# A change to a kernel

A Trainium2 kernel in raw Bass. Each change is traced through the code before it is run; then its result is given, and at the end why.

## The reference

~~~python
import numpy as np
import jax
import jax.numpy as jnp
def _softmax(x, axis=-1):
    return jax.nn.softmax(x, axis=axis)
def _gelu(x):
    return jax.nn.gelu(x, approximate=True)
def _silu(x):
    return jax.nn.silu(x)
def _sigmoid(x):
    return jax.nn.sigmoid(x)
def _layernorm(x, axis=-1, eps=1e-05):
    m = jnp.mean(x, axis=axis, keepdims=True)
    v = jnp.var(x, axis=axis, keepdims=True)
    return (x - m) / jnp.sqrt(v + eps)
def _scatter_add(tgt, idx, src, axis=0):
    return tgt.at[idx].add(src)
def _segment_sum(src, seg, n):
    return jax.ops.segment_sum(src, seg, n)
kernel_name = 'mk_rec_standalone_d1_rec_r8_8dce69'
def setup_inputs(seed: int=0):
    np.random.seed(seed)
    _w = jnp.asarray
    def _rec_inputs():
        import jax
        import jax.numpy as jnp
        _rk = jax.random.key(seed)
        r_inputs = -0.000520686 + 1.00062 * jax.random.normal(jax.random.fold_in(_rk, 1), (512, 32, 32), jnp.float32)
        return r_inputs
    r_inputs = _rec_inputs()
    def _L0_rec_setup():
        import jax, jax.numpy as jnp
        import numpy as np
        B, N, K = (256, 32, 32)
        CIN_SIZE = [128, 128]
        key = jax.random.key(seed)
        k1, k2, k3 = jax.random.split(key, 3)
        inputs = jax.random.normal(k1, (B, N, K), dtype=jnp.float32)
        W0 = jax.random.normal(k2, (N * N, CIN_SIZE[0]), dtype=jnp.float32) * 0.04
        W1 = jax.random.normal(k3, (N * CIN_SIZE[0], CIN_SIZE[1]), dtype=jnp.float32) * 0.02
        return {'inputs': inputs, 'W0': W0, 'W1': W1}
    _L0_rec_all = _L0_rec_setup()
    _L0_rec_in = {k: v for k, v in _L0_rec_all.items() if k in ('W0', 'W1')}
    del _L0_rec_all
    return {'r_inputs': r_inputs, 'L0_rec_W0': _L0_rec_in['W0'], 'L0_rec_W1': _L0_rec_in['W1']}
def reference(r_inputs, L0_rec_W0, L0_rec_W1):
    import jax
    import jax.numpy as jnp
    def _L0_rec_ref(inputs, W0, W1):
        import jax, jax.numpy as jnp
        import numpy as np
        B, N, K = (256, 32, 32)
        CIN_SIZE = [128, 128]
        b, n, k = inputs.shape
        x = inputs
        res = []
        for W in (W0, W1):
            prev = x.shape[1]
            z = jnp.einsum('bhd,bmd->bhmd', inputs, x).reshape(b, n * prev, k)
            x = jnp.einsum('bpd,pj->bjd', z, W)
            res.append(x)
        out = jnp.sum(jnp.concatenate(res, axis=1), axis=-1)
        return out
    y = _L0_rec_ref(r_inputs, L0_rec_W0, L0_rec_W1)
    return y
_drawn_inputs = setup_inputs
def setup_inputs(seed=0):
    import zlib
    import numpy as np
    out = dict(_drawn_inputs(seed))
    spreads = {}
    factors = {}
    for name, (base, spread) in spreads.items():
        noise = np.random.default_rng([zlib.crc32(name.encode()), seed]).standard_normal(out[name].shape)
        drawn = base * np.exp(spread * noise) if base else spread * noise
        out[name] = jnp.asarray(drawn.astype(out[name].dtype))
    for name, factor in factors.items():
        out[name] = (out[name] * factor).astype(out[name].dtype)
    return out
~~~

## The kernel

This version passes the check below.

~~~python
from contextlib import ExitStack
import concourse.bass as bass
from concourse import mybir
F32 = mybir.dt.float32
ALU = mybir.AluOpType
ACT = mybir.ActivationFunctionType
P = 128
BATCH, FIELDS, DIMS, J = 512, 32, 32, 128
HALF, EIGHT, FOUR = FIELDS // 2, FIELDS // 4, FIELDS // 8
HALVES, BLOCKS, QUARTETS = 2, FIELDS // EIGHT, FIELDS // FOUR
GROUP_B = P // DIMS
QUAD = 4
OCT = 2 * QUAD
OCTS = BATCH // (OCT * GROUP_B)
X_PARTS = 4
PART_OCTS = OCTS // X_PARTS
Z_RING, XE_RING = 4, 3
CHUNKS = 2
CHUNK_OCTS = OCTS // CHUNKS
CHUNK_B = BATCH // CHUNKS
SIDE_B = CHUNK_B // 2
QUAD_B = QUAD * GROUP_B
EXTRA = FIELDS // 2
X_COLS = FIELDS + EXTRA
SLOT_GROUPS = 8
SLOTS_EACH = FIELDS // SLOT_GROUPS
GRAM_SLOTS = 8
PIECES = QUARTETS
EXTRA_ROUNDS = 2
NEAR, EXTRA_AT = 0, PIECES
FAR = EXTRA_AT + EXTRA_ROUNDS
ACROSS = FAR + PIECES
STAGED = ACROSS + PIECES
ACROSS_ORDER = (0, 1, 4, 5, 2, 3, 6, 7)
NATURAL1, NATURAL2 = PIECES, PIECES // 2
WARM = 6
HJ = FIELDS * J
BATCH_COLS = 64
CHUNK_G = CHUNK_OCTS * OCT
XB_PARTS = 2
PART_G = CHUNK_G // XB_PARTS
def mosaic4_kernel(nc, x_dims, w0_turned, w0_rows, w1, out):
    with ExitStack() as ctx:
        def sb(name, shape, dt=F32):
            return ctx.enter_context(nc.sbuf_tensor(name, shape, dt))
        def sem(name):
            return ctx.enter_context(nc.semaphore(name))
        x = sb("x", [P, CHUNK_G, FIELDS])
        xe = [sb(f"xe{r}", [P, OCT, X_COLS]) for r in range(XE_RING)]
        xb = sb("xb", [P, 2, CHUNK_G, FIELDS])
        z1 = [sb(f"z1_{r}", [P, OCT, P]) for r in range(Z_RING)]
        z2 = [sb(f"z2_{r}", [P, OCT, P]) for r in range(Z_RING)]
        t1 = sb("t1", [P, FIELDS, CHUNK_B])
        t2 = sb("t2", [P, HALF, CHUNK_B])
        te = sb("te", [P, FIELDS, SIDE_B])
        v1 = sb("v1", [P, FIELDS, J])
        v2 = sb("v2", [P, HALF, J])
        flip1 = sb("flip1", [P, FIELDS, J])
        flip2 = sb("flip2", [P, HALF, J])
        gram = flip2[:, :, :].rearrange("p s j -> p (s j)").rearrange("p (c k b) -> p c k b", c=2, k=GRAM_SLOTS)
        near_stage = t1[:, 0:2 * PIECES, :].rearrange("p (s h) n -> p s (h n)", s=PIECES)
        extra_stage = v2[:, 0:HALF // 2, :].rearrange("p (s h) n -> p s (h n)", s=EXTRA_ROUNDS)
        far_stage = te[:, :, :].rearrange("p (s h) n -> p s (h n)", s=PIECES)
        across_stage = flip2[:, :, :].rearrange("p (s h) n -> p s (h n)", s=PIECES // 2)
        across_flip_stage = flip1[:, 0:HALF, :].rearrange("p (s h) n -> p s (h n)", s=PIECES // 2)
        w1_sb = sb("w1_sb", [P, FIELDS, J])
        w0_sb = sb("w0_sb", [P, FIELDS, FIELDS])
        te_slots = w0_sb[:, :, :].rearrange("p v h -> p (v h)").rearrange("p (c k b) -> p c k b", c=2, k=SLOTS_EACH)
        w_rows_sb = sb("w_rows_sb", [P, GRAM_SLOTS, J])
        w_cross = sb("w_cross", [P, FIELDS, FIELDS])
        ve = w_cross[:, HALF:FIELDS, :].rearrange("p v h -> p (v h)").rearrange("p (k j) -> p k j", j=J)
        moved_e = w_cross[:, 0:HALF, :].rearrange("p v h -> p (v h)").rearrange("p (k j) -> p k j", j=J)
        w_cross_flip = sb("w_cross_flip", [P, BLOCKS, FIELDS, FOUR])
        w_half = sb("w_half", [P, HALVES, EIGHT, HALF])
        w_half_flip = sb("w_half_flip", [P, HALVES, HALF, EIGHT])
        w_pairs1 = sb("w_pairs1", [P, P])
        w_pairs2 = sb("w_pairs2", [P, P])
        w_extra = sb("w_extra", [P, 2, 2, QUARTETS])
        out_sb = sb("out_sb", [P, 2, CHUNK_B])
        t1_ps = [ctx.enter_context(nc.psum_tensor(f"t1_ps{k}", [P, 2, 512], F32)) for k in range(2)]
        side_ps = [ctx.enter_context(nc.psum_tensor(f"side_ps{k}", [P, 2, 512], F32)) for k in range(2)]
        banks = [ps[:, row, :] for ps in (t1_ps[0], side_ps[0], t1_ps[1], side_ps[1]) for row in range(2)]
        acc_ps = [side_ps[1][:, 1, :], side_ps[0][:, 1, :]]
        natural_ps = banks[:-1]
        d_row1 = nc.dram_tensor("d_row1", (P, FIELDS, J), F32, kind="Internal").ap()
        d_flip1 = nc.dram_tensor("d_flip1", (FIELDS, P, J), F32, kind="Internal").ap()
        d_row2 = nc.dram_tensor("d_row2", (P, HALF, J), F32, kind="Internal").ap()
        d_flip2 = nc.dram_tensor("d_flip2", (HALF, P, J), F32, kind="Internal").ap()
        d_square = nc.dram_tensor("d_square", (2, QUARTETS, FIELDS, J), F32, kind="Internal").ap()
        d_extra = nc.dram_tensor("d_extra", (EXTRA, FIELDS, J), F32, kind="Internal").ap()
        d_te = nc.dram_tensor("d_te", (2, X_COLS, FIELDS, SIDE_B), F32, kind="Internal").ap()
        w0_loaded = sem("w0_loaded")
        w1_loaded = [sem(f"w1_loaded{k}") for k in range(PIECES)]
        w_rows_loaded = sem("w_rows_loaded")
        x_loaded = [sem(f"x_loaded{n}") for n in range(X_PARTS)]
        zeros_made = sem("zeros_made")
        w_cross_cleared = sem("w_cross_cleared")
        xb_cleared = sem("xb_cleared")
        xb_loaded = [sem(f"xb_loaded{n}") for n in range(XB_PARTS)]
        w_cross_made = sem("w_cross_made")
        w_extra_made = sem("w_extra_made")
        w_cross_flip_made = sem("w_cross_flip_made")
        w_half_made = sem("w_half_made")
        w_pairs_made = sem("w_pairs_made")
        staged_done = sem("staged_done")
        staged_copied = sem("staged_copied")
        flips_cleared = sem("flips_cleared")
        near_stored = sem("near_stored")
        far_stored = sem("far_stored")
        extra_stored = sem("extra_stored")
        across_stored = sem("across_stored")
        across_flip_stored = sem("across_flip_stored")
        natural_done = sem("natural_done")
        ve_loaded = sem("ve_loaded")
        moved1_loaded = sem("moved1_loaded")
        moved2_loaded = sem("moved2_loaded")
        natural_added = sem("natural_added")
        v_added = sem("v_added")
        ve_added = sem("ve_added")
        z1_made = sem("z1_made")
        z2_made = sem("z2_made")
        t1_done = sem("t1_done")
        t2_done = sem("t2_done")
        te_done = sem("te_done")
        t1_copied = sem("t1_copied")
        t2_copied = sem("t2_copied")
        te_copied = sem("te_copied")
        te_stored = sem("te_stored")
        te_slots_loaded = sem("te_slots_loaded")
        gram_loaded = sem("gram_loaded")
        t_used = sem("t_used")
        acc_done = sem("acc_done")
        acc_copied = sem("acc_copied")
        out_stored = sem("out_stored")
        ze_made = sem("ze_made")
        xe_copied = sem("xe_copied")
        Z1_OPS = 3
        CROSS_OPS = (1, 3, 5, 6)
        NEAR_STORES, EXTRA_STORES = 8, 4
        LATER = tuple(range(CHUNK_OCTS, CHUNK_OCTS + XE_RING))
        def own_groups(o):
            first = o % CHUNK_OCTS * OCT
            return slice(first, first + OCT)
        block = ctx.enter_context(nc.Block())
        @block.sync
        def _(sp):
            def load_x(n):
                first = n % XB_PARTS * PART_G
                groups = slice(first, first + PART_G)
                cols = slice(n * PART_G * FIELDS, (n + 1) * PART_G * FIELDS)
                if n == XB_PARTS:
                    sp.wait_ge(z2_made, CHUNK_OCTS)
                    sp.wait_ge(ze_made, CHUNK_OCTS)
                    sp.wait_ge(xe_copied, CHUNK_OCTS)
                sp.dma_start(x[:, groups, :].rearrange("p g f -> p (g f)"), x_dims[:, cols]).then_inc(x_loaded[n], 16)
            def load_w1(k):
                rows = slice(k * FOUR, (k + 1) * FOUR)
                sp.dma_start(w1_sb[:, rows, :], w1[:, rows, :]).then_inc(w1_loaded[k], 16)
            near_rows = d_row1[0:64, :, :].rearrange("(n r) h j -> n (r h) j", n=QUARTETS)
            near_flips = d_flip1[:, 0:64, :].rearrange("h (n r) j -> h n (r j)", n=QUARTETS)
            def near_cells(v, w, width=1):
                return near_stage[v * FIELDS:P, :, w * J:(w + width) * J]
            def clear_flips():
                sp.wait_ge(zeros_made, 1)
                zeros = out_sb[0:FIELDS, :, :].rearrange("p k b -> p (k b)").rearrange("p (n j) -> p n j", j=J)
                for r in (3, 6):
                    for n in range(2):
                        half = slice(n * 4, (n + 1) * 4)
                        sp.dma_start(near_flips[:, half, r * J:(r + 1) * J], zeros).then_inc(flips_cleared, 16)
            def store_near_rows():
                sp.wait_ge(staged_copied, EXTRA_AT)
                for w, v, r in ((0, 1, 0), (1, 1, 3), (2, 2, 6)):
                    count = (FOUR - v) * FIELDS
                    target = near_rows[:, r * FIELDS:r * FIELDS + count, :].rearrange("n p j -> p n j")
                    sp.dma_start(target, near_cells(v, w)).then_inc(near_stored, 16)
            def store_near_flips():
                for v, w, r in ((0, 1, 0), (1, 2, 4), (2, 3, 7)):
                    count = FOUR - w
                    sp.dma_start(near_flips[:, :, r * J:(r + count) * J],
                                 near_cells(v, w, count)[0:FIELDS, :, :]).then_inc(near_stored, 16)
            def store_squares():
                for c, v in enumerate((0, 3)):
                    sp.dma_start(d_square[c].rearrange("n h j -> h n j"), near_cells(v, v)[0:FIELDS, :, :])\
                        .then_inc(near_stored, 16)
            def store_far(k):
                q, upper = divmod(k, 2)
                rows = slice(64 + q * 16, 80 + q * 16)
                sp.wait_ge(staged_copied, FAR + k + 1)
                if upper:
                    target = d_flip1[:, rows, :].rearrange("h (v w) j -> h v (w j)", v=FOUR)
                    sp.dma_start(target, far_stage[:, k, :]).then_inc(far_stored, 16)
                else:
                    target = d_row1[rows, :, :].rearrange("(w v) h j -> (v h) w j", w=FOUR)
                    sp.dma_start(target, far_stage[:, k, :].rearrange("p (w j) -> p w j", j=J)).then_inc(far_stored, 16)
            def store_across(half):
                sp.wait_ge(staged_copied, ACROSS + 2 * half + 2)
                target = d_row2[half * 64:(half + 1) * 64, :, :].rearrange("(w v) h j -> (v h) w j", v=EIGHT)
                cells = across_stage[:, 2 * half:2 * half + 2, :].rearrange("p s (w j) -> p (s w) j", j=J)
                sp.dma_start(target, cells).then_inc(across_stored, 16)
            def store_across_flips(half):
                sp.wait_ge(staged_copied, ACROSS + PIECES // 2 + 2 * half + 2)
                target = d_flip2[:, half * 64:(half + 1) * 64, :].rearrange("h (v w) j -> h v (w j)", v=EIGHT)
                cells = across_flip_stage[:, 2 * half:2 * half + 2, :].rearrange("p s n -> p (s n)")
                sp.dma_start(target, cells).then_inc(across_flip_stored, 16)
            def store_extra():
                sp.wait_ge(staged_copied, EXTRA_AT + EXTRA_ROUNDS)
                for c in range(4):
                    target = d_extra.rearrange("e (r c k) j -> e r c (k j)", r=EXTRA_ROUNDS, c=4)[:, :, c, :]
                    sp.dma_start(target, extra_stage[c * 32:c * 32 + EXTRA, :, :]).then_inc(extra_stored, 16)
            def load_extra():
                sp.wait_ge(extra_stored, 16 * EXTRA_STORES)
                sp.wait_ge(near_stored, 16 * NEAR_STORES)
                sp.dma_start(ve.rearrange("p h j -> p (h j)"),
                             d_extra.rearrange("e (s k) j -> (e s) (k j)", s=SLOT_GROUPS)).then_inc(ve_loaded, 16)
                sp.dma_start(moved_e.rearrange("p h j -> p (h j)"),
                             d_square.rearrange("c n (s k) j -> (c n s) (k j)", s=SLOT_GROUPS)).then_inc(ve_loaded, 16)
            def load_rows1():
                sp.wait_ge(near_stored, 16 * NEAR_STORES)
                sp.wait_ge(far_stored, 16 * PIECES)
                sp.dma_start(v1[:, :, :].rearrange("p h j -> p (h j)"), d_row1.rearrange("r h j -> r (h j)"))\
                    .then_inc(moved1_loaded, 16)
            def load_flips1():
                sp.wait_ge(near_stored, 16 * NEAR_STORES)
                sp.wait_ge(far_stored, 16 * PIECES)
                sp.wait_ge(flips_cleared, 16 * 4)
                sp.wait_ge(across_flip_stored, 16 * HALVES)
                sp.dma_start(flip1[:, :, :], d_flip1.rearrange("h r j -> r h j")).then_inc(moved1_loaded, 16)
            def load_rows2():
                sp.wait_ge(across_stored, 16 * HALVES)
                sp.wait_ge(extra_stored, 16 * EXTRA_STORES)
                sp.dma_start(v2[:, :, :].rearrange("p h j -> p (h j)"), d_row2.rearrange("r h j -> r (h j)"))\
                    .then_inc(moved2_loaded, 16)
            def load_flips2():
                sp.wait_ge(across_flip_stored, 16 * HALVES)
                sp.wait_ge(across_stored, 16 * HALVES)
                sp.dma_start(flip2[:, :, :], d_flip2.rearrange("h r j -> r h j")).then_inc(moved2_loaded, 16)
            def store_te(c):
                sp.wait_ge(te_copied, CHUNK_OCTS * (c + 1))
                for side in range(2):
                    rows = slice(side * 64, side * 64 + X_COLS)
                    sp.dma_start(d_te[side].rearrange("e h b -> e (h b)"),
                                 te[rows, :, :].rearrange("p h b -> p (h b)")).then_inc(te_stored, 16)
                sp.wait_ge(te_stored, 32 * (c + 1))
                if c == 0:
                    sp.wait_ge(v_added, NATURAL1 + NATURAL2)
                else:
                    sp.wait_ge(acc_done, c)
                R = FIELDS * SIDE_B
                S = X_COLS * R
                slots = bass.AP(d_te.tensor, d_te.offset + FIELDS * R,
                                [[SLOTS_EACH * SIDE_B, P], [S, 2], [1, SLOTS_EACH * SIDE_B]])
                sp.dma_start(te_slots.rearrange("p c k b -> p c (k b)"), slots)\
                    .then_inc(te_slots_loaded, 16)
                grams = bass.AP(d_te.tensor, d_te.offset,
                                [[GRAM_SLOTS * SIDE_B, P], [S, 2], [1, GRAM_SLOTS * SIDE_B]])
                sp.dma_start(gram.rearrange("p c k b -> p c (k b)"), grams).then_inc(gram_loaded, 16)
            def store_out(c):
                sp.wait_ge(acc_copied, c + 1)
                cols = slice(c * CHUNK_B, (c + 1) * CHUNK_B)
                sp.dma_start(out[J:2 * J, cols], out_sb[:, 0, :]).then_inc(out_stored, 16)
                sp.dma_start(out[0:J, cols], out_sb[:, 1, :]).then_inc(out_stored, 16)
            sp.dma_start(w0_sb[:, :, :].rearrange("p v h -> p (v h)"), w0_turned).then_inc(w0_loaded, 16)
            for k in range(PIECES):
                load_w1(k)
            load_x(0)
            load_x(1)
            clear_flips()
            store_near_rows()
            store_near_flips()
            store_squares()
            for k in range(PIECES):
                store_far(k)
            load_rows1()
            for half in range(HALVES):
                store_across_flips(half)
            load_flips1()
            for half in range(HALVES):
                store_across(half)
            store_extra()
            load_rows2()
            load_flips2()
            load_extra()
            sp.dma_start(w_rows_sb[:, :, :].rearrange("p k j -> p (k j)"), w0_rows).then_inc(w_rows_loaded, 16)
            for n in range(2, X_PARTS):
                load_x(n)
            store_te(0)
            store_out(0)
            store_te(1)
            store_out(1)
            sp.wait_ge(out_stored, 32 * CHUNKS)
        @block.gpsimd
        def _(pool):
            pool.memset(out_sb[:, :, :], 0.0).then_inc(zeros_made, 1)
            for q in range(BLOCKS):
                own = slice(q * EIGHT, (q + 1) * EIGHT)
                pool.memset(w_cross[:, own, own], 0.0).then_inc(w_cross_cleared, 1)
            pool.memset(xb[:, :, :, :], 0.0).then_inc(xb_cleared, 1)
            pool.wait_ge(xb_cleared, 1)
            for c in range(CHUNKS):
                if c > 0:
                    pool.wait_ge(te_done, CHUNK_OCTS * c)
                    pool.wait_ge(moved2_loaded, 16 * 2)
                for n in range(XB_PARTS):
                    first = c * CHUNK_G + n * PART_G
                    cols = slice(first * FIELDS, (first + PART_G) * FIELDS)
                    for b in range(GROUP_B):
                        rows = slice(b * DIMS, (b + 1) * DIMS)
                        pool.dma_start(xb[rows, b % 2, n * PART_G:(n + 1) * PART_G, :].rearrange("p g f -> p (g f)"),
                                       x_dims[rows, cols]).then_inc(xb_loaded[n], 16)
        @block.vector
        def _(dve):
            turned = w0_sb[:, :, :].rearrange("p v h -> p h v")
            def cross_weights():
                dve.wait_ge(w0_loaded, 16)
                for q in range(BLOCKS):
                    own = slice(q * EIGHT, (q + 1) * EIGHT)
                    for others in (slice(0, q * EIGHT), slice((q + 1) * EIGHT, FIELDS)):
                        if others.start < others.stop:
                            dve.tensor_tensor(w_cross[:, own, others], w0_sb[:, own, others], turned[:, own, others],
                                              ALU.add).then_inc(w_cross_made, 1)
            def cross_flip_weights():
                dve.wait_ge(w_cross_cleared, BLOCKS)
                dve.wait_ge(w_cross_made, CROSS_OPS[-1])
                lower = w_cross[:, :, :].rearrange("p (q v) h -> p q h v", q=BLOCKS)[:, :, :, 0:FOUR]
                dve.tensor_copy(w_cross_flip[:, :, :, :], lower).then_inc(w_cross_flip_made, 1)
            def half_weights():
                for n in range(HALVES):
                    v, h = n * HALF, slice((1 - n) * HALF, (2 - n) * HALF)
                    lower, upper = slice(v, v + EIGHT), slice(v + EIGHT, v + HALF)
                    dve.tensor_tensor(w_half[:, n, :, :], w0_sb[:, upper, h], turned[:, upper, h], ALU.add)\
                        .then_inc(w_half_made, 1)
                    dve.tensor_tensor(w_half_flip[:, n, :, :], w0_sb[:, h, lower], turned[:, h, lower], ALU.add)\
                        .then_inc(w_half_made, 1)
            def view(of, first, second, dims):
                steps = [[a * FIELDS + b, n] for n, a, b in dims]
                start = of[:, first, second:second + 1]
                return bass.AP(start.tensor, start.offset, [list(start.ap[0])] + steps)
            def both(target, u, v, dims):
                flipped = [(n, b, a) for n, a, b in dims]
                return dve.tensor_tensor(target, view(w0_sb, u, v, dims), view(w0_sb, v, u, flipped), ALU.add)
            def extra_weights():
                for copy in range(2):
                    dve.tensor_copy(w_extra[:, copy, :, :], view(w0_sb, 0, 0, [(2, 3, 3), (8, 4, 4)]))\
                        .then_inc(w_extra_made, 1)
            def pair_weights():
                near = w_pairs1[:, 0:64].rearrange("p (n r) -> p n r", n=QUARTETS)
                for r, u, v, count in ((0, 0, 1, 3), (4, 1, 2, 2), (7, 2, 3, 1)):
                    both(near[:, :, r:r + count], u, v, [(8, 4, 4), (count, 0, 1)]).then_inc(w_pairs_made, 1)
                for r, u in ((3, 1), (6, 2)):
                    dve.tensor_copy(near[:, :, r], view(w0_sb, u, u, [(8, 4, 4)])).then_inc(w_pairs_made, 1)
                both(w_pairs1[:, 64:128].rearrange("p (n i m) -> p n i m", n=4, i=4), 0, 4,
                     [(4, 8, 8), (4, 1, 0), (4, 0, 1)]).then_inc(w_pairs_made, 1)
                both(w_pairs2[:, :].rearrange("p (n i m) -> p n i m", n=2, i=8), 0, 8,
                     [(2, 16, 16), (8, 1, 0), (8, 0, 1)]).then_inc(w_pairs_made, 1)
            def products(o):
                r = o % Z_RING
                xs = x[:, own_groups(o), :].rearrange("p g f -> p (g f)")
                if o % PART_OCTS == 0:
                    dve.wait_ge(x_loaded[o // PART_OCTS], 16)
                if o >= Z_RING:
                    dve.wait_ge(t1_done, o - Z_RING + 1)
                    dve.wait_ge(t2_done, o - Z_RING + 1)
                four = xs.rearrange("p (g n i) -> p g n i", g=OCT, i=4)
                near = z1[r][:, :, 0:64].rearrange("p g (n r) -> p g n r", n=QUARTETS)
                shape = [P, OCT, QUARTETS, 2, 3]
                dve.tensor_tensor(near[:, :, :, 0:6].rearrange("p g n (u v) -> p g n u v", u=2),
                                  four[:, :, :, 0:2].unsqueeze(4).broadcast_to(shape),
                                  four[:, :, :, 1:4].unsqueeze(3).broadcast_to(shape), ALU.mult).then_inc(z1_made, 1)
                shape = [P, OCT, QUARTETS, 2]
                dve.tensor_tensor(near[:, :, :, 6:8], four[:, :, :, 2:3].broadcast_to(shape), four[:, :, :, 2:4], ALU.mult)\
                    .then_inc(z1_made, 1)
                eight = xs.rearrange("p (g n i) -> p g n i", g=OCT, i=8)
                shape = [P, OCT, 4, 4, 4]
                dve.tensor_tensor(z1[r][:, :, 64:128].rearrange("p g (n i m) -> p g n i m", n=4, i=4),
                                  eight[:, :, :, 0:4].unsqueeze(4).broadcast_to(shape),
                                  eight[:, :, :, 4:8].unsqueeze(3).broadcast_to(shape), ALU.mult).then_inc(z1_made, 1)
                half = xs.rearrange("p (g n i) -> p g n i", g=OCT, i=16)
                shape = [P, OCT, 2, 8, 8]
                dve.tensor_tensor(z2[r][:, :, :].rearrange("p g (n i m) -> p g n i m", n=2, i=8),
                                  half[:, :, :, 0:8].unsqueeze(4).broadcast_to(shape),
                                  half[:, :, :, 8:16].unsqueeze(3).broadcast_to(shape), ALU.mult).then_inc(z2_made, 1)
            def corners(o):
                xs = x[:, own_groups(o), :].rearrange("p g f -> p (g f)")
                corners = xs.rearrange("p (g n i) -> p g i n", g=OCT, i=4)[:, :, 0:4:3, :]
                if o >= XE_RING:
                    dve.wait_ge(te_done, o - XE_RING + 1)
                dve.tensor_tensor(xe[o % XE_RING][:, :, FIELDS:X_COLS].rearrange("p g (c n) -> p g c n", c=2),
                                  corners, corners, ALU.mult).then_inc(ze_made, 1)
            def add_extra():
                dve.wait_ge(ve_loaded, 16 * 2)
                dve.tensor_tensor(ve, ve, moved_e, ALU.add).then_inc(ve_added, 1)
            def v_piece(n, flipped):
                of = (flip1 if flipped else v1) if n < NATURAL1 else (flip2 if flipped else v2)
                k = n if n < NATURAL1 else n - NATURAL1
                return of[:, k * FOUR:(k + 1) * FOUR, :].rearrange("p h j -> p (h j)")
            def add_natural(n):
                if n == 0:
                    dve.wait_ge(moved1_loaded, 16 * 2)
                if n == NATURAL1:
                    dve.wait_ge(moved2_loaded, 16 * 2)
                dve.wait_ge(natural_done, n + 1)
                dve.tensor_tensor(v_piece(n, False), natural_ps[n % len(natural_ps)], v_piece(n, False), ALU.add)\
                    .then_inc(natural_added, 1)
            def add_flipped(n):
                dve.wait_ge(natural_added, n + 1)
                dve.tensor_tensor(v_piece(n, False), v_piece(n, False), v_piece(n, True), ALU.add).then_inc(v_added, 1)
            cross_weights()
            extra_weights()
            cross_flip_weights()
            half_weights()
            pair_weights()
            for o in range(CHUNK_OCTS):
                products(o)
                if o >= Z_RING - XE_RING:
                    corners(o - Z_RING + XE_RING)
            for o in range(CHUNK_OCTS - Z_RING + XE_RING, CHUNK_OCTS):
                corners(o)
            for n in range(NATURAL1 + NATURAL2):
                add_natural(n)
                if n > 0:
                    add_flipped(n - 1)
            add_flipped(NATURAL1 + NATURAL2 - 1)
            add_extra()
            for o in range(CHUNK_OCTS, OCTS):
                products(o)
                if o >= CHUNK_OCTS + Z_RING - XE_RING:
                    corners(o - Z_RING + XE_RING)
            for o in range(OCTS - Z_RING + XE_RING, OCTS):
                corners(o)
        @block.scalar
        def _(act):
            def copy_staged(i):
                act.wait_ge(staged_done, i + 1)
                if i < EXTRA_AT:
                    target = near_stage[:, i, :]
                elif i < FAR:
                    target = extra_stage[:, i - EXTRA_AT, :]
                elif i < ACROSS:
                    target = far_stage[:, i - FAR, :]
                elif i < ACROSS + PIECES // 2:
                    target = across_stage[:, i - ACROSS, :]
                else:
                    target = across_flip_stage[:, i - ACROSS - PIECES // 2, :]
                act.activation(target, banks[i % len(banks)], ACT.Copy).then_inc(staged_copied, 1)
            def copy_x(o):
                if o % PART_OCTS == 0:
                    act.wait_ge(x_loaded[o // PART_OCTS], 16)
                if o >= XE_RING:
                    act.wait_ge(te_done, o - XE_RING + 1)
                act.activation(xe[o % XE_RING][:, :, 0:FIELDS], x[:, own_groups(o), :], ACT.Copy).then_inc(xe_copied, 1)
            def by_batch(pair):
                return pair[:, :, :].rearrange("p q (b n) -> p (q b) n", n=BATCH_COLS)
            def columns(tile, o):
                at = (o % CHUNK_OCTS) * QUAD_B
                return tile[:, :, :].rearrange("p k (c b) -> p c k b", c=2)[:, :, :, at:at + QUAD_B]
            def copy_t1(o):
                act.wait_ge(t1_done, o + 1)
                if o == 0:
                    act.wait_ge(near_stored, 16 * NEAR_STORES)
                act.activation(columns(t1, o), by_batch(t1_ps[o % 2]).rearrange("p b (c h) -> p c h b", c=2), ACT.Copy)\
                    .then_inc(t1_copied, 1)
            def copy_t2(o):
                act.wait_ge(t2_done, o + 1)
                act.wait_ge(te_done, o + 1)
                halves = by_batch(side_ps[o % 2])[:, :, 0:FIELDS].rearrange("p b (c s) -> p c s b", c=2)
                act.activation(columns(t2, o), halves, ACT.Copy).then_inc(t2_copied, 1)
            def copy_te(o):
                at = (o % CHUNK_OCTS) * QUAD_B
                act.wait_ge(te_done, o + 1)
                if o == 0:
                    act.wait_ge(far_stored, 16 * PIECES)
                act.activation(te[:, :, at:at + QUAD_B], by_batch(side_ps[o % 2])[:, :, FIELDS:].rearrange("p b h -> p h b"),
                               ACT.Copy).then_inc(te_copied, 1)
            def copy_acc(c):
                act.wait_ge(acc_done, c + 1)
                if c > 0:
                    act.wait_ge(out_stored, 32 * c)
                act.activation(out_sb[:, :, :].rearrange("p k b -> p (k b)"), acc_ps[c], ACT.Copy).then_inc(acc_copied, 1)
            for i in range(STAGED):
                copy_staged(i)
                if ACROSS <= i < ACROSS + XE_RING:
                    copy_x(i - ACROSS)
            for o in range(OCTS):
                c = o // CHUNK_OCTS
                if c > 0 and o % CHUNK_OCTS == 0:
                    act.wait_ge(t_used, c)
                    act.wait_ge(te_stored, 32 * c)
                    copy_acc(c - 1)
                copy_t1(o)
                copy_t2(o)
                copy_te(o)
                if o + XE_RING < OCTS and o + XE_RING not in LATER:
                    copy_x(o + XE_RING)
                if o + 1 == CHUNK_OCTS:
                    for later in LATER:
                        copy_x(later)
            copy_acc(CHUNKS - 1)
        @block.tensor
        def _(pe):
            def w1_piece(k):
                return w1_sb[:, k * FOUR:(k + 1) * FOUR, :].rearrange("p h j -> p (h j)")
            def staged_bank(i):
                if i >= len(banks):
                    pe.wait_ge(staged_copied, i - len(banks) + 1)
                return banks[i % len(banks)]
            def natural_bank(n):
                if n >= len(natural_ps):
                    pe.wait_ge(natural_added, n - len(natural_ps) + 1)
                else:
                    bank_emptied(n)
                return natural_ps[n % len(natural_ps)]
            def bank_emptied(n):
                o = CHUNK_OCTS - 2 + n // 4
                if n % 4 < 2:
                    pe.wait_ge(t1_copied, o + 1)
                else:
                    pe.wait_ge(t2_copied, o + 1)
                    pe.wait_ge(te_copied, o + 1)
            def staged_out(slot):
                last = max(i for i in range(STAGED) if i % len(banks) == slot)
                pe.wait_ge(staged_copied, last + 1)
            def warm_up():
                zeros = out_sb[:, :, :].rearrange("p k b -> p (k b)")
                pe.wait_ge(zeros_made, 1)
                for n in range(WARM):
                    pe.matmul(acc_ps[0][:, 0:CHUNK_B], zeros[:, 0:P], zeros[:, 0:CHUNK_B], start=True, stop=True)
            def near_products():
                pe.wait_ge(w_cross_cleared, BLOCKS)
                for k in range(PIECES):
                    pe.wait_ge(w_cross_made, CROSS_OPS[k // 2])
                    pe.wait_ge(w1_loaded[k], 16)
                    pe.matmul(staged_bank(NEAR + k), w_cross[:, k * FOUR:(k + 1) * FOUR, :], w1_piece(k), start=True, stop=True)\
                        .then_inc(staged_done, 1)
            def extra_products():
                pe.wait_ge(w_extra_made, 2)
                for e in range(EXTRA_ROUNDS):
                    bank = staged_bank(EXTRA_AT + e)
                    for c in range(4):
                        last = pe.matmul(bank[c * 32:(c + 1) * 32, :], w_extra[:, :, :, :].rearrange("p k c n -> p (k c n)"),
                                         w1_piece(e * 4 + c), start=True, stop=True, tile_position=(0, c * 32))
                    last.then_inc(staged_done, 1)
            def far_products():
                pe.wait_ge(w_cross_flip_made, 1)
                for k in range(PIECES):
                    q, upper = divmod(k, 2)
                    weights = w_cross_flip[:, q, :, :] if upper else w_cross[:, (k + 1) * FOUR:(k + 2) * FOUR, :]
                    pe.matmul(staged_bank(FAR + k), weights, w1_piece(k), start=True, stop=True)\
                        .then_inc(staged_done, 1)
            def across_products():
                pe.wait_ge(w_half_made, 2 * HALVES)
                for n, k in enumerate(ACROSS_ORDER):
                    half, upper = k // 4, k // 2 % 2
                    weights = w_half_flip[:, half, :, :] if upper else w_half[:, half, :, :]
                    pe.matmul(staged_bank(ACROSS + n), weights, w1_piece(k),
                              start=True, stop=True).then_inc(staged_done, 1)
            def natural_products():
                pe.wait_ge(w_pairs_made, 7)
                for n in range(NATURAL1):
                    pe.matmul(natural_bank(n), w_pairs1[:, :], w1_piece(n), start=True, stop=True)\
                        .then_inc(natural_done, 1)
                for n in range(NATURAL1, NATURAL1 + NATURAL2):
                    bank = natural_bank(n)
                    k = n - NATURAL1
                    pe.matmul(bank[0:64, :], w_pairs2[:, 0:64], w1_piece(NATURAL2 + k), start=True, stop=True,
                              tile_position=(0, 0))
                    pe.matmul(bank[64:128, :], w_pairs2[:, 64:128], w1_piece(k), start=True, stop=True,
                              tile_position=(0, 64)).then_inc(natural_done, 1)
            def cubes(o):
                z, e, p = o % Z_RING, o % XE_RING, o % 2
                first = (o % CHUNK_OCTS) * OCT
                pe.wait_ge(xb_loaded[first // PART_G], 16 * GROUP_B * (o // CHUNK_OCTS + 1))
                pe.wait_ge(z1_made, Z1_OPS * (o + 1))
                if o >= 2:
                    pe.wait_ge(t1_copied, o - 1)
                else:
                    staged_out(4 * o)
                    staged_out(4 * o + 1)
                def batches(g, row, fields):
                    return xb[row * 64:row * 64 + 64, :, first + g, fields]
                def part(row):
                    return slice(row * 64, row * 64 + 64)
                for g in range(OCT):
                    side, i = divmod(g, QUAD)
                    for row in range(2):
                        for col in range(2):
                            last = pe.matmul(t1_ps[p][part(col), row, :].rearrange("p (i b c h) -> p i c b h", i=QUAD, b=2, c=2)
                                             [:, i, side], z1[z][part(row), g, part(col)],
                                             batches(g, row, slice(0, FIELDS)),
                                             start=True, stop=True, tile_position=(row * 64, col * 64))
                last.then_inc(t1_done, 1)
                pe.wait_ge(z2_made, o + 1)
                if o >= 2:
                    pe.wait_ge(t2_copied, o - 1)
                    pe.wait_ge(te_copied, o - 1)
                else:
                    staged_out(4 * o + 2)
                    staged_out(4 * o + 3)
                if o == CHUNK_OCTS + 1:
                    pe.wait_ge(acc_copied, 1)
                for g in range(OCT):
                    side, i = divmod(g, QUAD)
                    for row in range(2):
                        for col, others in enumerate((slice(HALF, FIELDS), slice(0, HALF))):
                            last = pe.matmul(side_ps[p][part(col), row, :].rearrange("p (i b k s) -> p i k b s", i=QUAD, b=2, s=HALF)
                                             [:, i, side], z2[z][part(row), g, part(col)],
                                             batches(g, row, others),
                                             start=True, stop=True, tile_position=(row * 64, col * 64))
                last.then_inc(t2_done, 1)
                pe.wait_ge(ze_made, o + 1)
                pe.wait_ge(xe_copied, o + 1)
                for i in range(QUAD):
                    for row in range(2):
                        for side in range(2):
                            g = side * QUAD + i
                            last = pe.matmul(side_ps[p][side * 64:side * 64 + X_COLS, row, :]
                                             .rearrange("p (i b k h) -> p i k b h", i=QUAD, b=2, k=2)[:, i, 1], xe[e][part(row), g, :],
                                             batches(g, row, slice(0, FIELDS)),
                                             start=True, stop=True, tile_position=(row * 64, side * 64))
                last.then_inc(te_done, 1)
            def output(c):
                pe.wait_ge(t1_copied, CHUNK_OCTS * (c + 1))
                cube, square = acc_ps[c][:, 0:CHUNK_B], acc_ps[c][:, CHUNK_B:2 * CHUNK_B]
                if c > 0:
                    pe.wait_ge(t2_copied, OCTS - 1)
                    pe.wait_ge(te_copied, OCTS - 1)
                for h in range(FIELDS):
                    if c == 0 and h % FOUR == 0:
                        pe.wait_ge(v_added, h // FOUR + 1)
                    pe.matmul(cube, v1[:, h, :], t1[:, h, :], start=(h == 0), stop=False)
                pe.wait_ge(t2_copied, CHUNK_OCTS * (c + 1))
                for s in range(HALF):
                    if c == 0 and s % FOUR == 0:
                        pe.wait_ge(v_added, NATURAL1 + s // FOUR + 1)
                    last = pe.matmul(cube, v2[:, s, :], t2[:, s, :], start=False, stop=False)
                last.then_inc(t_used, 1)
                pe.wait_ge(te_slots_loaded, 16 * (c + 1))
                if c == 0:
                    pe.wait_ge(ve_added, 1)
                    pe.wait_ge(w_rows_loaded, 16)
                for s in range(SLOTS_EACH):
                    pe.matmul(cube, ve[:, s, :], te_slots[:, :, s, :], start=False, stop=(s == SLOTS_EACH - 1))
                pe.wait_ge(gram_loaded, 16 * (c + 1))
                for s in range(GRAM_SLOTS):
                    last = pe.matmul(square, w_rows_sb[:, s, :], gram[:, :, s, :],
                                     start=(s == 0), stop=(s == GRAM_SLOTS - 1))
                last.then_inc(acc_done, 1)
            warm_up()
            near_products()
            extra_products()
            far_products()
            across_products()
            for o in range(CHUNK_OCTS):
                cubes(o)
            natural_products()
            output(0)
            for o in range(CHUNK_OCTS, OCTS):
                cubes(o)
            output(1)
def kernel(r_inputs, L0_rec_W0, L0_rec_W1):
    import numpy as np
    import concourse.bacc as bacc
    from concourse.bass_utils import run_bass_kernel_spmd
    x = np.asarray(r_inputs).reshape(CHUNKS, 2, CHUNK_OCTS, 2, QUAD, 2, FIELDS, DIMS)
    by_dim = x.transpose(3, 5, 7, 0, 2, 1, 4, 6).reshape(P, OCTS * OCT, FIELDS)
    w0 = np.asarray(L0_rec_W0)
    arrays = {
        "x_dims": by_dim.reshape(P, -1),
        "w0_turned": w0.T,
        "w0_rows": w0.reshape(P, GRAM_SLOTS * J),
        "w1": np.asarray(L0_rec_W1).reshape(FIELDS, P, J).transpose(1, 0, 2),
    }
    arrays = {name: np.ascontiguousarray(a) for name, a in arrays.items()}
    nc = bacc.Bacc("TRN2", target_bir_lowering=False, num_devices=1)
    args = [nc.dram_tensor(name, a.shape, F32, kind="ExternalInput").ap() for name, a in arrays.items()]
    out = nc.dram_tensor("out", (2 * J, BATCH), F32, kind="ExternalOutput").ap()
    mosaic4_kernel(nc, *args, out)
    result = run_bass_kernel_spmd(nc, [arrays], core_ids=[0])
    return np.ascontiguousarray(result.results[0]["out"].T)
~~~

## The check

Each version is built for the chip and then run in the instruction-level simulator with its race detector on. The run must end, and the outputs must be finite and agree with the reference within bounds. A version can fail by a data race, a semaphore race, a deadlock, NaN or inf, wrong values, a read of memory that it has not written, or a refusal by the build. The simulator fills memory that was never written with NaN and refuses most reads of bytes that still belong to an earlier tile.

## Change 1, to the kernel above

~~~diff
--- before.py
+++ after.py
@@ -39,7 +39,7 @@
 CHUNK_G = CHUNK_OCTS * OCT
 XB_PARTS = 2
 PART_G = CHUNK_G // XB_PARTS
-def mosaic4_kernel(nc, x_dims, w0_turned, w0_rows, w1, out):
+def mosaicv_kernel(nc, x_dims, w0_turned, w0_rows, w1, out):
     with ExitStack() as ctx:
         def sb(name, shape, dt=F32):
             return ctx.enter_context(nc.sbuf_tensor(name, shape, dt))
@@ -142,6 +142,8 @@
             first = o % CHUNK_OCTS * OCT
             return slice(first, first + OCT)
         block = ctx.enter_context(nc.Block())
+        def by_batch(pair):
+            return pair[:, :, :].rearrange("p q (b n) -> p (q b) n", n=BATCH_COLS)
         @block.sync
         def _(sp):
             def load_x(n):
@@ -386,6 +388,16 @@
                     dve.wait_ge(te_done, o - XE_RING + 1)
                 dve.tensor_tensor(xe[o % XE_RING][:, :, FIELDS:X_COLS].rearrange("p g (c n) -> p g c n", c=2),
                                   corners, corners, ALU.mult).then_inc(ze_made, 1)
+            def copy_te(o):
+                at = (o % CHUNK_OCTS) * QUAD_B
+                dve.wait_ge(te_done, o + 1)
+                dve.wait_ge(t2_copied, o + 1)
+                if o == 0:
+                    dve.wait_ge(far_stored, 16 * PIECES)
+                if o == CHUNK_OCTS:
+                    dve.wait_ge(te_stored, 32)
+                dve.tensor_copy(te[:, :, at:at + QUAD_B], by_batch(side_ps[o % 2])[:, :, FIELDS:].rearrange("p b h -> p h b"))\
+                    .then_inc(te_copied, 1)
             def add_extra():
                 dve.wait_ge(ve_loaded, 16 * 2)
                 dve.tensor_tensor(ve, ve, moved_e, ALU.add).then_inc(ve_added, 1)
@@ -404,29 +416,28 @@
             def add_flipped(n):
                 dve.wait_ge(natural_added, n + 1)
                 dve.tensor_tensor(v_piece(n, False), v_piece(n, False), v_piece(n, True), ALU.add).then_inc(v_added, 1)
+            def chunk_products(c):
+                for k in range(CHUNK_OCTS + Z_RING):
+                    o = c * CHUNK_OCTS + k
+                    if k < CHUNK_OCTS:
+                        products(o)
+                    if Z_RING - XE_RING <= k < CHUNK_OCTS + Z_RING - XE_RING:
+                        corners(o - Z_RING + XE_RING)
+                    if k >= Z_RING:
+                        copy_te(o - Z_RING)
             cross_weights()
             extra_weights()
             cross_flip_weights()
             half_weights()
             pair_weights()
-            for o in range(CHUNK_OCTS):
-                products(o)
-                if o >= Z_RING - XE_RING:
-                    corners(o - Z_RING + XE_RING)
-            for o in range(CHUNK_OCTS - Z_RING + XE_RING, CHUNK_OCTS):
-                corners(o)
+            chunk_products(0)
             for n in range(NATURAL1 + NATURAL2):
                 add_natural(n)
                 if n > 0:
                     add_flipped(n - 1)
             add_flipped(NATURAL1 + NATURAL2 - 1)
             add_extra()
-            for o in range(CHUNK_OCTS, OCTS):
-                products(o)
-                if o >= CHUNK_OCTS + Z_RING - XE_RING:
-                    corners(o - Z_RING + XE_RING)
-            for o in range(OCTS - Z_RING + XE_RING, OCTS):
-                corners(o)
+            chunk_products(1)
         @block.scalar
         def _(act):
             def copy_staged(i):
@@ -448,8 +459,6 @@
                 if o >= XE_RING:
                     act.wait_ge(te_done, o - XE_RING + 1)
                 act.activation(xe[o % XE_RING][:, :, 0:FIELDS], x[:, own_groups(o), :], ACT.Copy).then_inc(xe_copied, 1)
-            def by_batch(pair):
-                return pair[:, :, :].rearrange("p q (b n) -> p (q b) n", n=BATCH_COLS)
             def columns(tile, o):
                 at = (o % CHUNK_OCTS) * QUAD_B
                 return tile[:, :, :].rearrange("p k (c b) -> p c k b", c=2)[:, :, :, at:at + QUAD_B]
@@ -464,13 +473,6 @@
                 act.wait_ge(te_done, o + 1)
                 halves = by_batch(side_ps[o % 2])[:, :, 0:FIELDS].rearrange("p b (c s) -> p c s b", c=2)
                 act.activation(columns(t2, o), halves, ACT.Copy).then_inc(t2_copied, 1)
-            def copy_te(o):
-                at = (o % CHUNK_OCTS) * QUAD_B
-                act.wait_ge(te_done, o + 1)
-                if o == 0:
-                    act.wait_ge(far_stored, 16 * PIECES)
-                act.activation(te[:, :, at:at + QUAD_B], by_batch(side_ps[o % 2])[:, :, FIELDS:].rearrange("p b h -> p h b"),
-                               ACT.Copy).then_inc(te_copied, 1)
             def copy_acc(c):
                 act.wait_ge(acc_done, c + 1)
                 if c > 0:
@@ -484,11 +486,9 @@
                 c = o // CHUNK_OCTS
                 if c > 0 and o % CHUNK_OCTS == 0:
                     act.wait_ge(t_used, c)
-                    act.wait_ge(te_stored, 32 * c)
                     copy_acc(c - 1)
                 copy_t1(o)
                 copy_t2(o)
-                copy_te(o)
                 if o + XE_RING < OCTS and o + XE_RING not in LATER:
                     copy_x(o + XE_RING)
                 if o + 1 == CHUNK_OCTS:
@@ -673,6 +673,6 @@
     nc = bacc.Bacc("TRN2", target_bir_lowering=False, num_devices=1)
     args = [nc.dram_tensor(name, a.shape, F32, kind="ExternalInput").ap() for name, a in arrays.items()]
     out = nc.dram_tensor("out", (2 * J, BATCH), F32, kind="ExternalOutput").ap()
-    mosaic4_kernel(nc, *args, out)
+    mosaicv_kernel(nc, *args, out)
     result = run_bass_kernel_spmd(nc, [arrays], core_ids=[0])
     return np.ascontiguousarray(result.results[0]["out"].T)
~~~

### Trace

1. Hunks in order.
 - The kernel function is renamed at its definition and, in the last hunk, at its call.
 - `by_batch` moves to the outer scope.
 - Vector gains `copy_te(o)`: it reads `side_ps[o % 2]`, writes `te`, waits on te_done, t2_copied, far_stored (o = 0) and te_stored (o = 8), and increments te_copied.
 - `chunk_products(c)` replaces both product/corner loops.
 - Scalar loses `by_batch`, `copy_te`, its far_stored wait and its te_stored wait.

2. Constants: OCTS = 512/(8·4) = 16, CHUNK_OCTS = 8, Z_RING = 4, XE_RING = 3, QUAD_B = 16. The source pair is [P,2,512], and `by_batch` makes [P,16,64]. Columns 32: give [P,16,32], turned to [P,32,16]. The target `te[:, :, at:at+16]` is [P,32,16], with at = 0..112 inside SIDE_B = 128. Vector may read PSUM, there is one PSUM input, the output is fp32 in SBUF, and (q b) merges because 8·64 = 512. The operand is legal. `by_batch` is defined before either block uses it.

3. Is every loop item covered? k runs 0..11. Products occur at k = 0..7, corners(o−1) at k = 1..8, and copy_te(o−4) at k = 4..11. For c = 0 that is products 0–7, corners 0–7, copies 0–7; for c = 1 it is 8–15 for all three. te_copied reaches 8, then 16, matching `CHUNK_OCTS * (c + 1)`.

4. Does the delayed copy starve TensorE into a cycle? cubes(m) waits `te_copied, o - 1`, so cubes(2) needs copy_te(0), at k = 4. Before that, products(4) needs t1_done 1 and t2_done 1, and corners(3) needs te_done 1. All come from cubes(0), which needs only z1_made 3, z2_made 1, ze_made 1 (corners(0), k = 1), xe_copied 1 and staged copies. At k = 6, products(6) and corners(5) need cubes(2), which needs te_copied 1, given at k = 4. copy_te(2) then needs t2_copied 3, which Scalar gives after te_done 3. No cycle.

5. Tail of chunk 0: k = 8 runs corners(7), needing te_done 5, then copy_te(4). cubes(6) needs te_copied 5 from k = 8, and cubes(7) needs te_copied 6 from k = 9. copy_te(6) and copy_te(7) follow at k = 10 and 11. Scalar's copy_t2(o) waits only on PE counters, and its copy_x(o+3) on te_done o+1. This end closes too.

6. The first copy waits far_stored 128. Sync reaches the far stores through zeros_made and staged_copied, and staged_copied needs the weight ops placed before chunk_products(0). Nothing there waits for z or te. `far_stage` shares te's bytes; all eight far stores have finished reading when 128 arrives, and each store waited for Scalar's staged write. The new writer is therefore ordered after both DMA reads and Scalar writes of te.

7. Middle of the kernel: Vector finishes copy_te(7) before add_natural(0). natural_products sits behind cubes(7). Bank 2 waits te_copied 7 (copy_te(6) emptied side_ps[0]), and bank 6 waits te_copied 8. output(0) uses side_ps[1] row 1, not in natural_ps; natural_bank(6) has already made PE wait t2_copied 8 and te_copied 8. Both readers of that accumulator bank are done.

8. Bank conflict between Scalar and Vector reads? The Trainium skill's PSUM page counts two engines on one bank × quadrant as a collision, reads included. copy_te(o) waits `t2_copied, o + 1`, so Scalar's read of side_ps[o%2] has completed. Scalar's next read of that pair is copy_t2(o+2), needing t2_done o+3, and those matmuls wait te_copied o+1. Meanwhile Scalar may touch t1_ps or the other side pair: different banks. The PE write of cubes(o+2) has the same te_copied guard.

9. The accumulator banks: copy_acc(0) reads side_ps[1] row 1 after acc_done 1, while Vector's earliest new read, copy_te(8), waits te_done 9, uses side_ps[0] and also waits t2_copied 9, which follows copy_acc(0). cubes(9) keeps its acc_copied 1 wait. output(1) writes side_ps[0] row 1 after t2_copied 15 and te_copied 15, so copies of o = 14 are complete; copy_te(15) reads side_ps[1]. copy_acc(1) likewise reads side_ps[0]. No shared bank.

10. Chunk 1's te overwrite: copy_te(8) waits te_stored 32, both 16-count stores of chunk 0. Chunk 1's stores need te_copied 16, which is downstream of this wait, so no later DMA can fill the 32. Can Vector wait for ever here? store_te(0) needs te_copied 8, already given; load_x(2), load_x(3) before it need z2_made 8, ze_made 8 and xe_copied 8. Scalar supplies copies 3–7 during o = 0..4. It resolves.

11. At chunk 1's start, products(12) needs t1_done 9, hence cubes(8), hence output(0). That output needs v_added 12 and ve_added, issued before chunk_products(1), plus te_slots and gram loads that Sync issues after te_stored 32 and v_added 12. cubes(8) and cubes(9) need te_copied 7 and 8, present; cubes(10) needs 9, from k = 4. The last trip copies o = 15 at k = 11 after te_done 16.

12. What did the removed Scalar waits also protect? Scalar no longer writes te; t1 and t2 reuse is held by t_used 1. `d_te` is overwritten in store_te(1) after te_copied 16; the chain passes te_done 9, and PE had waited te_slots_loaded 16 and gram_loaded 16 in output(0), so both old DRAM reads are finished. out_sb reuse keeps acc_done and out_stored.

13. Unwritten bytes? Partitions 48–63 and 112–127 are outside the 48-row te products, but Vector copies all 128. near_products filled every full 512-column bank of `banks`, so those cells hold finite data, and the stores take only rows 0–47 and 64–111. te columns are disjoint between the trips of one chunk and no same-engine read follows the write.

14. Weighing: no cycle, unguarded bank or miscount was found. The riskiest access is Vector's read of side_ps beside Scalar's; `dve.wait_ge(t2_copied, o + 1)` closes it, with PE's te_copied wait on the other side. The te overwrite is closed by `te_stored, 32`. The forecast is a pass.

Verdict before the run: it passes the check (chance of passing: 93 in 100).

### Result

The version passed the check. It also gave the right result on a Trainium2 chip.

## Why change 1 passed

A near version failed with a data race:

~~~text
PsumBankConflict: PSUM bank conflict (core 0): DVE READ(side_ps0) and the earlier Activation READ(side_ps0) both use PSUM bank 4, partitions 0-31, and nothing orders them: the earlier instruction is Activation instruction #31 and engine DVE is only synchronized with Activation instructions through #29.
Prior Instruction I-473 : ACT Activation wait:S[te_done]>=1 out=[dt.float32@t2_set:[[4096, 128], [128, 2], [256, 16], [1, 16]]] in=[dt.float32@side_ps0_set:[[1024, 128], [1, 32], [64, 16]], 0, 1, 0] func=ActivationFunctionType.Copy  update:S[t2_copied]++1
[cut]
~~~

From that version to this one:

~~~diff
--- before.py
+++ after.py
@@ -392,4 +392,5 @@
                 at = (o % CHUNK_OCTS) * QUAD_B
                 dve.wait_ge(te_done, o + 1)
+                dve.wait_ge(t2_copied, o + 1)
                 if o == 0:
                     dve.wait_ge(far_stored, 16 * PIECES)
~~~

Moving `copy_te` to Vector puts two engines on one PSUM pair. Scalar's `copy_t2(o)` reads `side_ps[o % 2]` columns 0 to 31 of each batch, and Vector reads the remaining columns. The batches span both banks, so disjoint columns do not separate the engines.

Both copies wait for `te_done, o + 1`, so that wait releases them together. Before the change, Scalar's queue ran them one after the other. The line that now orders them is `dve.wait_ge(t2_copied, o + 1)`, an increment carried by Scalar's read itself.

The near version lacks only that line. Its message names the pair: Activation I-473, waiting `te_done>=1` and updating `t2_copied`, against a DVE read of `side_ps0` in bank 4. Counting 26 staged copies, three early `copy_x` and `copy_t1(0)` makes `copy_t2(0)` Activation #31. Vector was synchronized only through #29, the last staged copy, which PE's `staged_out` waits cover.

The rule is in the message and on the Trainium skill's PSUM page: ScalarE and VectorE reads of one bank × quadrant collide, even at disjoint columns. On the other side, PE's `te_copied, o - 1` wait keeps cubes(o) off the pair until Vector has finished copy_te(o-2).

The trace in hindsight. The forecast was right, for the real cause: step 8 decided it, with steps 7 and 9 covering the accumulator banks.

Step 4, "needs only z1_made 3, z2_made 1, ze_made 1": false. cubes(0) also waits `xb_loaded[0]` for 64; Pool's loads give that without waiting on Vector.

Step 8, "Scalar's next read of that pair is copy_t2(o+2)": false for o = 7 and o = 14, where it is copy_acc(0) and copy_acc(1). Step 7 covers the first, by `natural_bank(6)`'s wait for te_copied 8, and step 9 the second, by te_copied 15.

Step 10, "load_x(2), load_x(3) before it need z2_made 8": only load_x(2) has those waits; load_x(3) merely queues behind it.

The passed run settles the doubts about deadlock and te reuse in the simulator; the chip run gave the right result.

To carry over. When one of two PSUM copies moves from Scalar to Vector, check that a completion wait replaces the lost queue order wherever both read the same bank and quadrant, even at disjoint columns.
